# A change to a kernel

A Trainium2 kernel in raw Bass. Each change is traced through the code before it is run; then its result is given, and at the end why.

## The inputs

From the reference program:

~~~python
kernel_name = 'mk_perceiver_d1_seqx_r2_88ca54'
~~~

The reference program's inputs, by name, type and shape:

~~~text
x: float32 [8, 64, 512]
ctx_1024: float32 [8, 512, 512]
L0_xattn_w_cq: float32 [512]
L0_xattn_b_cq: float32 []
L0_xattn_w_c: float32 [512]
L0_xattn_b_c: float32 []
L0_xattn_w_q: float32 [512]
L0_xattn_b_q: float32 []
L0_xattn_W_l: float32 [512, 2048]
L0_xattn_b_l: float32 [512]
L0_attn_Wqkv_w: float32 [1536, 512]
L0_attn_Wqkv_b: float32 [1536]
L0_attn_conv_w: float32 [512, 512, 3]
L0_attn_conv_b: float32 [512]
L0_attn_out_w: float32 [512, 512]
L0_attn_out_b: float32 [512]
L0_ffn_gate_w: float32 [14, 512]
L0_ffn_w1: float32 [14, 512, 1024]
L0_ffn_b1: float32 [14, 1024]
L0_ffn_w2: float32 [14, 1024, 512]
L0_ffn_b2: float32 [14, 512]
~~~

## The kernel

This version passes the check below. Parts that the changes do not touch are left out, as marked.

~~~python
from contextlib import ExitStack
import concourse.bass as bass
from concourse import mybir
F32 = mybir.dt.float32
F32R = mybir.dt.float32r
I32 = mybir.dt.int32
U32 = mybir.dt.uint32
BF16 = mybir.dt.bfloat16
ALU = mybir.AluOpType
ACT = mybir.ActivationFunctionType
AX = mybir.AxisListType
P = 128
B, S = 8, 64
D = 512
# ... lines 15 to 17 left out
NT = N // P
# ... lines 19 to 22 left out
MAX_BLOCKS = E + (2 * N - 1) // P + 1
# ... lines 24 to 35 left out
def perceiver_kernel(nc, t, out):
    ctx = ExitStack()
    with ctx:
# ... lines 39 to 50 left out
        before = sb("before", [P, P])
# ... lines 52 to 65 left out
        b2_sb, b2_r = overlaid("b2_sb", "b2_r", [ROWS3, D])
        x_res = sb("x_res", [P, NT, D])
        cn, cn_hi = overlaid("cn", "cn_hi", [P, NT, D])
# ... lines 69 to 93 left out
        got = wqkv_flat[:, 0:2 * NT * D].rearrange("p (t c d) -> p t c d", t=NT, c=2)
        c_flat = c_raw[:, :, :].rearrange("p k n -> p (k n)")
        last_w, last_wT = (c_flat[:, at:at + 1024].rearrange("p (i t s) -> p i t s", i=2, t=NT) for at in (0, 1024))
# ... lines 97 to 120 left out
        ysb = A2[:, 5120:6144].rearrange("p (u d) -> p u d", u=2)
# ... lines 122 to 139 left out
        wtmp = sb("wtmp", [P, NT, E]); wselT = sb("wselT", [ROWS3, NT, P], F32R)
# ... lines 141 to 157 left out
                 [c_hi_flat[:, 0:F], c_hi_flat[:, F:2 * F],
                  w1_lo[:, 1, 2 * F:3 * F], w1_lo[:, 1, 3 * F:4 * F]]]
        ahead_raw = [[wqkv_flat[:, 0:F], wqkv_flat[:, F:2 * F], A2[:, 0:F], A2[:, F:2 * F]],
                     [c_raw_flat[:, 0:F], c_raw_flat[:, F:2 * F],
                      w1[:, 1, 2 * F:3 * F], w1[:, 1, 3 * F:4 * F]]]
        ahead_hi = [[wqkv_lo_flat[:, (2 + k) * F:(3 + k) * F] for k in range(KT)],
                    [w1_lo[:, 0, 0:F], w1_lo[:, 0, F:2 * F], w1_hi[:, 1, 2 * F:3 * F], w1_hi[:, 1, 3 * F:4 * F]]]
        wsel3 = att_f[:, 0:NT * ROWS3].rearrange("p (t e) -> p t e", t=NT)
        spread_rows = (attT[:, :, :], att[:, :].rearrange("p (t n) -> p t n", t=NT))
        slots_c = A2[:, 4096:4096 + 2 * (NT - 1) * E].rearrange("p (c t e) -> p c t e", c=2, t=NT - 1)
        bm, bv = (A2[:, at:at + OVER * E * MORE].rearrange("p (o i) -> p o i", o=OVER) for at in (6144, 6656))
        cnt = c2q[:, 3 * P:3 * P + NT * 2 * E].rearrange("p (t e) -> p t e", t=NT)
        blk_f = sb("blk_f", [P, 2, MAX_BLOCKS]); blk_i = sb("blk_i", [P, 2, MAX_BLOCKS], I32)
        steps = sb("steps", [P, 4])
        np_f = sb("np_f", [P, 4]); np_s = sb("np_s", [P, 2]); pairs_i = sb("pairs_i", [P, 2], I32)
        b1_sb = sb("b1_sb", [P, 2, FT])
        banks = ctx.enter_context(nc.psum_tensor("banks", [P, 8, 512], F32))
        pb = [banks[:, i, :] for i in range(8)]
        Z = pb[0:4]
        SC, TR, CQ, MI = pb[4:8]
        FB, PT, TB, PS, PO = pb[0:2], pb[2:4], pb[4], banks[:, 5:7, :], pb[7]
        LG = pb[6][:, 0:E]
        CNT = [pb[6][:, 32:32 + 2 * E]] + [pb[7][:, 0:2 * E]] * (NT - 1)
        HALF = (pb[4][:, 0:D // 2], pb[5][:, 0:D // 2])
        HP, HT, XT, YP = (pb[0:2], pb[2:4]), pb[4:6], pb[6], pb[7]
        XF = pb[2:4]
        x_in = [sem(f"x_in{n}") for n in range(NT)]
        qkv_high, qk_low, c_low = map(sem, ("qkv_high", "qk_low", "c_low"))
        wl_high, wl_low = sem("wl_high"), sem("wl_low")
        part_high = [sem(f"part_high{q}") for q in range(4)]; part_low = [sem(f"part_low{q}") for q in range(4)]
        conv_high, conv_low, pool_low, o_low = map(sem, ("conv_high", "conv_low", "pool_low", "o_low"))
        part_taken = sem("part_taken")
        q2c_taken, small_in = sem("q2c_taken"), sem("small_in")
        first_psum, zeros_ready = sem("first_psum"), sem("zeros_ready")
        wqkv_in, conv_in, wo_in, params_in = map(sem, ("wqkv_in", "conv_in", "wo_in", "params_in"))
        ctxT_in, ctxN_in = sem("ctxT_in"), sem("ctxN_in")
        wl_in = [sem(f"wl_in{i}") for i in range(4)]
        wl_first_in = [sem(f"wl_first_in{i}") for i in range(2)]
        w1_in, w2_in, b1_in = ([sem(f"{w}_in{u}") for u in range(2)] for w in ("w1", "w2", "b1"))
        consts, pool_step = sem("consts"), sem("pool_step")
        dve_step = sem("dve_step")
        normed, var_ready, root_ready = sem("normed"), sem("var_ready"), sem("root_ready")
        cT_psum, cT_ready, cw_ready = sem("cT_psum"), sem("cT_ready"), sem("cw_ready")
        s_psum, nmax_ready, exp_done, r_psum = map(sem, ("s_psum", "nmax_ready", "exp_done", "r_psum"))
        aT_psum, aT_ready, cq_psum, c2q_ready = map(sem, ("aT_psum", "aT_ready", "cq_psum", "c2q_ready"))
        c2qT_psum, c2qT_ready, cc_ready = map(sem, ("c2qT_psum", "c2qT_ready", "cc_ready"))
        m_ready, mT_psum, msub_ready, mexp_done = map(sem, ("m_ready", "mT_psum", "msub_ready", "mexp_done"))
        mn_ready, mn_psum, batt_ready, q2c_psum = map(sem, ("mn_ready", "mn_psum", "batt_ready", "q2c_psum"))
        cqT_ready, z_psum, pads_ready = sem("cqT_ready"), sem("z_psum"), sem("pads_ready")
        v_ready, fill_taken = sem("v_ready"), sem("fill_taken")
        filled = sem("filled")
        vx_in = [sem(f"vx_in{n}") for n in range(NT)]
# ... lines 210 to 214 left out
        before_ready, last_psum, last_taken = sem("before_ready"), sem("last_psum"), sem("last_taken")
# ... lines 216 to 226 left out
        hT_psum, gelu_done, y_psum = map(sem, ("hT_psum", "gelu_done", "y_psum"))
# ... lines 228 to 230 left out
        y_free = [sem(f"y_free{u}") for u in range(2)]
        y_gathered = [[sem(f"y_gathered{n}_{c}") for c in range(2)] for n in range(NT)]
        half_psum, half_taken = sem("half_psum"), sem("half_taken")
        clipped, out_stored = sem("clipped"), sem("out_stored")
        final_ready, final_last = sem("final_ready"), sem("final_last")
        block = ctx.enter_context(nc.Block())
        def tile(n):
            return slice(n * P, (n + 1) * P)
        def gate_bank(n):
            return pb[5] if n else TB
# ... lines 241 to 244 left out
        BEFORE = [("qk", 0, f) for f in range(0, 2 * KT, 2)]
# ... lines 246 to 250 left out
        def conv_half(i):
            return CONV_ORDER[i // 2], slice(2 * (i % 2), 2 * (i % 2) + 2), slice(
# ... lines 253 to 257 left out
        def sixth(i):
            return slice(D * i // 2, D * (i + 1) // 2)
        def sixth_hi(i):
            return qkv_hi[i // 2][:, :, D * (i % 2) // 2:D * (i % 2 + 1) // 2]
        def wl_half(i):
            at = KT * WL_ORDER[i // 2] + KT * (i % 2) // 2
            return slice(at, at + KT // 2)
# ... lines 265 to 273 left out
        def _(sp):
            def load_x(n):
                sp.dma_start(x_res[:, n, :], t["x"][tile(n), :]).then_inc(x_in[n], 16)
# ... lines 277 to 328 left out
            def load_half(b, half, arrived):
                u, at = b % 2, slice(2 * half * F, 2 * (half + 1) * F)
                sp.dma_start(w1[:, u, at].rearrange("p (k f) -> p k f", k=2),
                             t["w1"][b][:, 2 * half:2 * half + 2]) \
# ... lines 333 to 345 left out
            for u in range(2):
                sp.wait_ge(xT_psum, 3 + u)
                sp.dma_start(xg[:, u, :], rows_dram[(4 + u) * P:(5 + u) * P, :]).then_inc(xg_in[u], 16)
                sp.wait_ge(y_psum, 3 + u)
                sp.dma_start(w2[:, u, :].rearrange("p (k f) -> p k f", k=FT),
                             t["w2"][2 + u]).then_inc(w2_in[u], 16)
                sp.wait_ge(h_psum, 3 + u)
                sp.dma_start(w1[:, u, :].rearrange("p (k f) -> p k f", k=KT),
                             t["w1"][4 + u]).then_inc(w1_in[u], 16)
            pairs = pair_count(sp)
            def load_w2(b, u):
                e = expert_of(sp, b)
                sp.dma_start(w2[:, u, :].rearrange("p (k f) -> p k f", k=FT),
                             t["w2"][bass.ds(e, 1)].rearrange("o p k f -> p (o k) f")).then_inc(w2_in[u], 16)
            with sp.Fori(3, pairs) as i:
                for u in range(2):
                    sp.wait_ge(xT_psum, 2 * i + u - 1)
                    row = rows_of(sp, 2 * i + u)
                    sp.dma_start(xg[:, u, :], rows_dram.rearrange("(b p) d -> b p d", p=P)[bass.ds(row, 1)]
                                 .rearrange("o p d -> p (o d)")).then_inc(xg_in[u], 16)
                    sp.wait_ge(y_psum, 2 * i + u - 1)
                    load_w2(2 * i + u - 2, u)
                    e = expert_of(sp, 2 * i + u)
                    sp.wait_ge(h_psum, 2 * i + u - 1)
                    sp.dma_start(w1[:, u, :].rearrange("p (k f) -> p k f", k=KT),
# ... lines 371 to 386 stand in the diff
            def copy_cT(l, n):
                act.wait_ge(cT_psum, NT * l + n + 1)
                nc.scalar.activation((c_hi if l == 1 else cT)[:, :, tile(n)], turn_bank(l, n)[:, :].rearrange(
                    "p (k n) -> p k n", k=KT), ACT.Copy).then_inc(cT_ready, 1)
            def widen_first():
                act.wait_ge(small_in, 16)
                act.wait_ge(cT_ready, 1)
                for k in range(KT):
                    nc.scalar.activation(cwT[:, k, tile(0)], cT[:, k, tile(0)], ACT.Identity, bias=wq[:, k:k + 1],
                                         scale=wcq[:, k:k + 1]).then_inc(cw_ready, 1)
            def high_wl(i):
                act.wait_ge(wl_in[WL_ORDER[i // 2]] if i > 1 else wl_first_in[i], 16)
                nc.scalar.activation(wl_hi[:, wl_half(i), :], wl[:, wl_half(i), :], ACT.Copy).then_inc(wl_high, 1)
            def high_first():
                act.wait_ge(cT_psum, 1)
                nc.scalar.activation(pieces(0, 0)[:, 0], turn_bank(0, 0)[:, :].rearrange("p (k n) -> p k n", k=KT),
                                     ACT.Copy).then_inc(part_high[0], 1)
            def first_roots():
                act.wait_ge(var_ready, 1)
                nc.scalar.activation(steps[:, 0:1], eps[:, 0:1], ACT.Sqrt)
                act.wait_ge(var_ready, 2)
                nc.scalar.activation(sd[:, 0:1], mv[:, 0, 1:2], ACT.Sqrt, bias=eps[:, 0:1]).then_inc(root_ready, 1)
            def other_roots():
# ... lines 410 to 624 left out
            def high_w2(b, u, loaded):
                act.wait_ge(w2_in[u], loaded)
                for i in range(CH):
                    at = slice(2 * i * D, 2 * (i + 1) * D)
                    nc.scalar.activation(w2_hi[u][i], w2[:, u, at], ACT.Copy).then_inc(w2_high, 1)
            def store_first(b, u):
                act.wait_ge(y_taken, b + 2)
                act.dma_start(rows_dram[b * P:(b + 1) * P, :], ysb[:, u, :]).then_inc(y_free[u], 16)
            def store_y(b, u, turn=None):
                row = rows_of(act, b)
                if turn is not None:
                    act.wait_ge(y_psum, b + 3)
                    act.wait_ge(y_free[u], 16 * turn)
                    nc.scalar.activation(ysb[:, u, :], YP[:, :], ACT.Copy).then_inc(y_taken, 1)
                act.wait_ge(y_taken, b + 2)
                act.dma_start(rows_dram.rearrange("(b p) d -> b p d", p=P)[bass.ds(row, 1)]
                              .rearrange("o p d -> p (o d)"), ysb[:, u, :]).then_inc(y_free[u], 16)
# ... lines 642 to 667 left out
            last = act.value_load(pairs_i[0:1, 1:2], min_val=E // 2 - 1, max_val=MAX_BLOCKS // 2 - 1)
            gelu(2 * last + 1, 1, 16 * last + 16, True)
            act.wait_ge(y_free[1], 16 * last + 16)
            for c in range(2):
                act.wait_ge(half_psum, c + 1)
                nc.scalar.activation(ysb[:, 1, c * D // 2:(c + 1) * D // 2], HALF[c], ACT.Copy).then_inc(half_taken, 1)
                if c == 0:
                    act.wait_ge(lastT_psum, 2)
                    nc.scalar.activation(last_wT[:, 1], XT[:, :].rearrange("p (t n) -> p t n", t=NT),
                                         ACT.Copy).then_inc(half_taken, 1)
        @block.gpsimd
        def _(pool):
# ... lines 680 to 701 left out
            nc.gpsimd.memset(b2_r[:, :].bitcast(F32), 0.0).then_inc(zero_made, 1)
# ... lines 703 to 732 left out
                        nc.gpsimd.memset(o_lo[1][:, :, :, side:side + 1].bitcast(F32), 0.0).then_inc(pads_ready, 1)
                norm_probabilities(m)
            pool.wait_ge(rows_zeroed, 16)
            for n in range(NT):
                pool.wait_ge(slots_ready, n + 1)
                for c in range(2):
                    pool.indirect_dma_start(rows_dram, bass.IndirectOffsetOnAxis(ap=slot_i[:, c, n:n + 1], axis=0),
                                            cn[:, n, :], None).then_inc(scattered, 16)
            for u in range(2):
                nc.gpsimd.memset(ysb[:, u, :], 0.0).then_inc(y_free[u], 16)
            pairs = pair_count(pool)
            with pool.Fori(1, pairs) as i:
                for u in range(2):
                    e = expert_of(pool, 2 * i + u)
                    pool.wait_ge(gelu_done, 2 * i + u - 1)
                    pool.dma_start(b1_sb[:, u, :], t["b1T"][bass.ds(e, 1)].rearrange("o p f -> p (o f)")) \
                        .then_inc(b1_in[u], 16)
            pool.wait_ge(y_free[0], 16 * pairs)
            pool.sem_inc(gather_turn, 1)
            pool.wait_ge(y_free[1], 16 * pairs)
            pool.sem_inc(gather_turn, 1)
            for n in range(NT):
                for c in range(2):
# ... lines 756 to 762 stand in the diff
        @block.vector
        def _(dve):
            step = [0]
            def link(ins):
                step[0] += 1
                ins.then_inc(dve_step, 1)
                dve.wait_ge(dve_step, step[0])
            def variance(n):
                link(nc.vector.bn_stats(st[:, n, :], x_res[:, n, :]))
                nc.vector.bn_aggr(mv[:, n, :], st[:, n, :]).then_inc(var_ready, 1)
            def norm_by_root(n):
                dve.wait_ge(root_ready, 2 + n)
                link(nc.vector.reciprocal(rstd[:, n:n + 1], sd[:, n:n + 1]))
                nc.vector.tensor_scalar(cn[:, n, :], x_res[:, n, :], mv[:, n, 0:1], rstd[:, n:n + 1],
                                        ALU.subtract, ALU.mult).then_inc(normed, 1)
            def norm(n):
                link(nc.vector.bn_stats(st[:, n, :], x_res[:, n, :]))
                var, r, h = mv[:, n, 1:2], rstd[:, n:n + 1], sd[:, n:n + 1]
                link(nc.vector.bn_aggr(mv[:, n, :], st[:, n, :]))
                link(nc.vector.tensor_scalar(var, var, EPS, None, ALU.add))
                link(nc.vector.tensor_scalar(r.bitcast(I32), var.bitcast(I32), -0.5, 1597463007.0, ALU.mult, ALU.add))
                scale = 1.0
                for _ in range(3):
# ... lines 786 to 789 left out
                nc.vector.tensor_scalar(cn[:, n, :], x_res[:, n, :], mv[:, n, 0:1], r,
                                        ALU.subtract, ALU.mult).then_inc(normed, 1)
            def variance_first():
# ... lines 793 to 795 left out
                link(nc.vector.bn_stats(st[:, 0, :], x_res[:, 0, :]))
                nc.vector.bn_aggr(mv[:, 0, :], st[:, 0, :]).then_inc(var_ready, 1)
            def variance_others():
                for n in range(1, NT):
                    dve.wait_ge(x_in[n], 16)
                    link(nc.vector.bn_stats(st[:, n, :], x_res[:, n, :]))
# ... lines 802 to 805 left out
            def normalise(n):
                nc.vector.tensor_scalar(cn[:, n, :], x_res[:, n, :], mv[:, n, 0:1], rstd[:, n:n + 1],
# ... lines 808 to 812 left out
            def widen(n):
                dve.wait_ge(cT_ready, n + 1)
                for k in range(KT):
                    nc.vector.tensor_scalar(cwT[:, k, tile(n)], cT[:, k, tile(n)], wcq[:, k:k + 1], wq[:, k:k + 1],
                                            ALU.mult, ALU.add).then_inc(cw_ready, 1)
# ... lines 818 to 821 left out
            def token_sums(n):
                dve.wait_ge(r_psum, n + 1)
                dve.wait_ge(nmax_ready, n + 1)
                link(nc.vector.scalar_tensor_tensor(msum[:, n:n + 1], nmax[:, n:n + 1], -1.0, MI[:, 0:1],
                                                    ALU.mult, ALU.add))
                nc.vector.tensor_scalar(msum[:, n:n + 1], msum[:, n:n + 1], bsum[:, 0:1], None, ALU.add) \
# ... lines 828 to 834 left out
            def token_shares(n):
# ... lines 836 to 838 left out
                link(nc.vector.tensor_reduce(msb[:, :], mT[:, :, :], AX.X, ALU.add))
# ... lines 840 to 878 left out
            def add_z(n):
                dve.wait_ge(z_psum, n + 1)
                link(nc.vector.tensor_tensor(x_res[:, n, :], Z[n][:, :], x_res[:, n, :], ALU.add))
# ... lines 882 to 886 left out
            def add_bias(n):
                dve.wait_ge(normed, n + 1)
                link(nc.vector.tensor_tensor(x_res[:, n, :], x_res[:, n, :], bl_row[:, :], ALU.add))
            def split_b2():
                low, spare = b2_sb[32:32 + E, :], c_hi[32:32 + E, 0, :]
                link(nc.vector.tensor_copy(spare, low))
                link(nc.vector.tensor_tensor(b2_r[32:32 + E, :], low, spare.bitcast(F32), ALU.subtract))
                for at in (0, 64):
                    link(nc.vector.tensor_copy(b2_r[at:at + E, :], b2_sb[at:at + E, :]))
# ... lines 896 to 907 left out
            link(nc.vector.tensor_reduce(bsum[:, :], scal[:, :], AX.X, ALU.add))
# ... lines 909 to 968 left out
            link(nc.vector.tensor_scalar(beyond[:, :], expert_row[:, :], float(P * (MORE - 1)), float(P * (E - 1)),
                                         ALU.mult, ALU.add))
# ... lines 971 to 983 left out
            def sums(m):
# ... lines 985 to 987 left out
                link(nc.vector.tensor_reduce(hsum[:, m % 2, :], prb[:, m % 2], AX.X, ALU.add))
                nc.vector.reciprocal(hrec[:, m % 2, :], hsum[:, m % 2, :]).then_inc(hrec_ready, 1)
            def take_out(m):
                n = m % NT
                dve.wait_ge(o_psum, 2 * m + 2)
                for w in range(2):
# ... lines 994 to 999 left out
                    nc.vector.tensor_tensor(dst, src, bias, ALU.add).then_inc(o_ready, 1)
                if m >= NT:
                    return
                for w in range(2):
                    dve.wait_ge(o_ready, 2 * m + w + 1)
                    for hp in range(2):
                        k, b = w + 2 * hp, 2 * (n % 2)
                        at = 2 * P * w + P * hp
                        nc.vector.scalar_tensor_tensor(
# ... lines 1009 to 1011 left out
                            o_hi[:, k, 2 * n:2 * n + 2, 1:S + 1].bitcast(F32), ALU.add, ALU.subtract).then_inc(o_low, 1)
# ... lines 1013 to 1017 left out
            def add_out_bias(n):
                dve.wait_ge(normed, 2 * NT)
                link(nc.vector.tensor_tensor(x_res[:, n, :], x_res[:, n, :], ob_row[:, :], ALU.add))
            def finish(n):
                dve.wait_ge(out_psum, n + 1)
                nc.vector.tensor_tensor(x_res[:, n, :], pb[(len(FILLS) + n) % 2][:, :], x_res[:, n, :], ALU.add) \
# ... lines 1024 to 1029 left out
            def choose(n):
# ... lines 1031 to 1036 left out
                nc.vector.tensor_tensor(sel[:, n, :], oh[:, 0, n, :], oh[:, 1, n, :], ALU.add).then_inc(sel_ready, 1)
            def after_choice(n):
                nc.vector.tensor_scalar(lneg[:, n:n + 1], top[:, n, 0:1], -1.0, None, ALU.mult).then_inc(top_ready, 1)
                if n + 1 < NT:
                    dve.wait_ge(sel_ready, n + 1)
                    if n == 0:
                        ins = nc.vector.tensor_copy(sel_before[:, 1, :], sel[:, 0, :])
                    else:
                        ins = nc.vector.tensor_tensor(sel_before[:, n + 1, :], sel_before[:, n, :], sel[:, n, :],
                                                      ALU.add)
                    ins.then_inc(before_ready, 1)
                    dve.wait_ge(before_ready, n + 1)
# ... lines 1049 to 1052 left out
            def spread(n):
                link(nc.vector.scalar_tensor_tensor(rank[:, :], cnt[:, n, 0:2], 1.0, sel[:, n, 0:2],
                                                    ALU.add, ALU.mult))
                for e in range(2):
                    nc.vector.tensor_scalar(spread_rows[e][:, n, :], slot_row[:, :], rank[:, e:e + 1], None,
                                            ALU.is_equal).then_inc(spread_ready, 1)
                dve.wait_ge(spread_ready, 2 * n + 2)
            def place(n):
                pos = cnt[:, n, 0:E]
                link(nc.vector.scalar_tensor_tensor(far[:, :], pos, float(P), beyond[:, :], ALU.is_ge, ALU.mult))
                link(nc.vector.tensor_tensor(slot[:, :], pos, offset[:, :], ALU.add))
                link(nc.vector.tensor_tensor(slot[:, :], slot[:, :], far[:, :], ALU.add))
                link(nc.vector.tensor_tensor(slot_c[:, :, :], oh[:, :, n, :],
                                             slot[:, :].unsqueeze(1).to_broadcast([P, 2, E]), ALU.mult))
                link(nc.vector.tensor_reduce(slot_k[:, :, n], slot_c[:, :, :], AX.X, ALU.add))
                nc.vector.tensor_copy(slot_i[:, :, n], slot_k[:, :, n]).then_inc(slots_ready, 1)
            def place_rest():
                rest = slice(1, NT)
# ... lines 1071 to 1076 left out
                link(nc.vector.tensor_tensor(b, pos, offset[:, :].unsqueeze(1).to_broadcast(per), ALU.add))
                link(nc.vector.tensor_tensor(b, b, a, ALU.add))
                link(nc.vector.tensor_tensor(slots_c, oh[:, :, rest, :],
                                             b.unsqueeze(1).to_broadcast([P, 2, NT - 1, E]), ALU.mult))
                link(nc.vector.tensor_reduce(slot_k[:, :, rest], slots_c, AX.X, ALU.add))
                nc.vector.tensor_copy(slot_i[:, :, rest], slot_k[:, :, rest]).then_inc(slots_ready, NT - 1)
            def list_blocks():
# ... lines 1084 to 1087 left out
                link(nc.vector.tensor_tensor_scan(flat[0], ones[:, :], flat[1], 0.0, ALU.mult, ALU.add))
# ... lines 1089 to 1091 left out
                link(nc.vector.tensor_reduce(np_s[:, 0:1], np_f[:, :], AX.X, ALU.add))
                link(nc.vector.tensor_scalar(np_s[:, 1:2], np_s[:, 0:1], float(E // 2 - 1), None, ALU.add))
                link(nc.vector.tensor_scalar(np_s[:, 0:1], np_s[:, 0:1], float(E // 2), None, ALU.add))
# ... lines 1095 to 1098 left out
                for i in range(2):
                    link(nc.vector.tensor_tensor(bv, bm, flat[3 + i].unsqueeze(1).to_broadcast([P, OVER, E * MORE]),
                                                 ALU.mult))
                    link(nc.vector.tensor_reduce(blk_f[:, i, E:MAX_BLOCKS], bv, AX.X, ALU.add))
                link(nc.vector.tensor_scalar(blk_f[:, 1, E:MAX_BLOCKS], blk_f[:, 1, E:MAX_BLOCKS], -1.0,
                                             float(ROW_BLOCKS - 1), ALU.mult, ALU.add))
# ... lines 1105 to 1107 left out
            def find_last():
                dve.wait_ge(blocks_ready, 1)
                for c in range(2):
# ... lines 1111 to 1115 left out
                    link(nc.vector.tensor_reduce(base, steps[:, :], AX.X, ALU.add))
                    link(nc.vector.tensor_scalar(base, base, float(P), float(P * first - 1), ALU.mult, ALU.add))
            def last_places():
# ... lines 1119 to 1129 left out
                link(nc.vector.tensor_tensor(lpos[:, :, :], rel[:, :, 0], rel[:, :, 1], ALU.add))
                link(nc.vector.tensor_tensor(lw[:, :, :], ww[:, :, 0], ww[:, :, 1], ALU.add))
                link(nc.vector.tensor_tensor(wgot[:, :, :], shares, ww[:, 0], ALU.subtract))
                link(nc.vector.tensor_tensor(wgot[:, :, :], wgot[:, :, :], ww[:, 1], ALU.subtract))
            def split_lo(b, u, parts, done=0):
                for i, k in enumerate(parts):
                    dve.wait_ge(hi_ready, KT * b + done + i + 1)
                    part = slice(k * F, (k + 1) * F)
                    nc.vector.tensor_tensor(w1_lo[:, u, part], w1[:, u, part], w1_hi[:, u, part].bitcast(F32),
                                            ALU.subtract).then_inc(lo_ready, 1)
            def split_lo_ahead(b, parts):
                for k in parts:
                    dve.wait_ge(hi_ready, KT * b + k + 1)
                    nc.vector.tensor_tensor(ahead[b][k], ahead_raw[b][k], ahead_hi[b][k].bitcast(F32),
                                            ALU.subtract).then_inc(lo_ready, 1)
# ... lines 1145 to 1177 left out
            split_lo_ahead(0, range(2))
            take_out(3)
            softmax(4)
            split_lo_ahead(0, range(2, 3))
            sums(4)
            softmax(5)
            sums(5)
            take_out(4)
            softmax(6)
            split_lo_ahead(0, range(3, KT))
            sums(6)
            finish(0)
            take_out(5)
            norm(0)
            softmax(7)
            finish(1)
            take_out(6)
            sums(7)
            take_logits(0)
            variance(1)
            choose(0)
            after_choice(0)
            norm_by_root(1)
# ... lines 1201 to 1208 stand in the diff
            after_choice(1)
            place(0)
# ... lines 1211 to 1232 stand in the diff
                if not isinstance(b, int) or b:
                    dve.wait_ge(hT_psum, b)
                for c in range(2):
                    nc.vector.tensor_copy(hpre[:, c * 512:(c + 1) * 512], HP[u][c][:, :]).then_inc(hpre_ready, 1)
            def routing_shares():
                dve.wait_ge(lexp_done, 2 * NT)
                link(nc.vector.reciprocal(lsum[:, :], lsum[:, :]))
                link(nc.vector.tensor_tensor(top2[:, :, :], top2[:, :, :], lsum[:, :].unsqueeze(2)
                                             .to_broadcast([P, NT, 2]), ALU.mult))
                link(nc.vector.tensor_reduce(wsum[:, :], top2[:, :, :], AX.X, ALU.add))
                link(nc.vector.tensor_scalar(wsum[:, :], wsum[:, :], 1e-10, None, ALU.max))
                link(nc.vector.reciprocal(wsum[:, :], wsum[:, :]))
                link(nc.vector.tensor_tensor(wk[:, :, :], top2[:, :, :], wsum[:, :].unsqueeze(2)
                                             .to_broadcast([P, NT, 2]), ALU.mult))
                link(nc.vector.tensor_tensor(wtmp[:, :, :], oh[:, 0], wk[:, :, 0:1].to_broadcast([P, NT, E]), ALU.mult))
                link(nc.vector.tensor_tensor(wsel[:, :, :], oh[:, 1], wk[:, :, 1:2].to_broadcast([P, NT, E]), ALU.mult))
                link(nc.vector.memset(wsel3, 0.0))
                for at in (0, 32, 64):
                    ins = nc.vector.tensor_tensor(wsel3[:, :, at:at + E], wsel[:, :, :], wtmp[:, :, :], ALU.add)
                    if at < 64:
                        link(ins)
                ins.then_inc(wsel_ready, 1)
            def low_w2(b, u):
                for i in range(CH):
                    dve.wait_ge(w2_high, CH * b + i + 1)
                    at = slice(2 * i * D, 2 * (i + 1) * D)
# ... lines 1259 to 1264 left out
            def take_y(b, u, turn):
                dve.wait_ge(y_psum, b + 3)
                dve.wait_ge(y_free[u], 16 * turn)
                nc.vector.tensor_copy(ysb[:, u, :], YP[:, :]).then_inc(y_taken, 1)
# ... lines 1269 to 1283 left out
            link(nc.vector.tensor_copy(wselT[:, :, :], turned))
            nc.vector.tensor_tensor(wselT[64:ROWS3, :, :], turned[64:ROWS3], wselT[64:ROWS3, :, :].bitcast(F32),
# ... lines 1286 to 1288 left out
            low_w2(2, 0)
            low_h(2, 0)
            take_h(3, 1)
            pairs = pair_count(dve)
            with dve.Fori(2, pairs) as i:
                for u in range(2):
                    take_xT(2 * i + u, u)
                    split_lo(2 * i + u, u, range(KT))
                    low_w2(2 * i + u - 1, 1 - u)
                    low_h(2 * i + u - 1, 1 - u)
                    take_h(2 * i + u, u)
            last = dve.value_load(pairs_i[0:1, 1:2], min_val=E // 2 - 1, max_val=MAX_BLOCKS // 2 - 1)
            find_last()
            last_places()
            dve.wait_ge(y_psum, 2 * last + 2)
            for i in range(2):
                for n in range(NT):
                    ins = nc.vector.tensor_scalar(last_w[:, i, n, :], slot_row[:, :], lpos[:, i, n:n + 1],
                                                  lw[:, i, n:n + 1], ALU.is_equal, ALU.mult)
                ins.then_inc(last_ready, 1)
            take_y(2 * last, 0, last + 1)
            dve.wait_ge(lastT_psum, 1)
            nc.vector.tensor_copy(last_wT[:, 0], XT[:, :].rearrange("p (t n) -> p t n", t=NT)).then_inc(last_taken, 1)
            def add_gathered(n, c):
# ... lines 1313 to 1332 stand in the diff
            def transposes(bank, src):
                for k in range(KT):
                    ins = nc.tensor.transpose(bank[:, tile(k)], src[:, tile(k)], ident[:, :])
                return ins
            def turn_normed(l, n):
                pe.wait_ge(normed, NT * l + n + 1)
                transposes(turn_bank(l, n), cn[:, n, :]).then_inc(cT_psum, 1)
            def scores(n):
                pe.wait_ge(cw_ready, KT * (n + 1))
                pe.wait_ge(ctxT_in, 32 * (n + 1))
                if n:
                    pe.wait_ge(exp_done, n)
                for k in range(KT):
                    for j in range(2):
                        ins = mm(SC[S * j:S * (j + 1), :], cwT[:, k, n * P + S * j:n * P + S * (j + 1)],
                                 ctxT[:, j, k, :], start=(k == 0), stop=(k == KT - 1))
                ins.then_inc(s_psum, 1)
            def project(n, part, ks=range(KT)):
                pe.wait_ge(part_high[part], n + 1)
                high, low = pieces(part, n)[:, 0], pieces(part, n)[:, 1]
                if n == 0 and part == 0:
                    pe.wait_ge(wl_low, 1)
                    for k in range(2):
                        mm(Z[0][:, :], high[:, k, :], wl_hi[:, k, :], start=(k == 0), stop=False)
# ... lines 1357 to 1407 left out
            def batch_sums(n):
                pe.wait_ge(batt_ready, 2 * n + 2)
                for k in range(KT):
                    ins = mm(MI[:, Q2C + 2 * k:Q2C + 2 * k + 2], cn[:, n, tile(k)], batt[:, n, :],
# ... lines 1412 to 1478 left out
            def fill(*slot, parts=(0, 1)):
# ... lines 1480 to 1487 left out
                if what == "qk":
                    pe.wait_ge(cT_ready, NT + 2 * n + 2)
                    pe.wait_ge(qk_low, slot[2] // 2 + 1)
                    tokens = slice(2 * P * n, 2 * P * (n + 1))
# ... lines 1492 to 1513 left out
            def scores(m, half):
                n = m % NT
                if half == 0:
                    if m:
                        pe.wait_ge(sub_ready, m)
                    if m >= NT:
                        last = ("conv", n // 2, KT - 1)
                    else:
                        last = BEFORE[-1] if n < 2 else ("qk", 1, 6)
                    pe.wait_ge(fill_taken, piece(*last) + 1)
                    for b in range(2):
                        mm(PS[:, b, :], ident_bf[:, :], causal_bf[:, :, :].rearrange("p h k -> p (h k)"),
                           start=True, stop=False, skip_group_check=True)
                else:
                    pe.wait_ge(half_scored, m + 1)
                for c in range(KT):
                    for b in range(2):
                        r = 2 * half + b
                        for j in range(2):
                            rows = slice(DH * r, DH * (r + 1))
                            cols = slice(n * P + S * j, n * P + S * (j + 1))
                            at = 2 * P * half + S * c
                            ins = mm(PS[S * j:S * (j + 1), b, at:at + S], qT[rows, c, cols],
                                     kT[rows, c, cols], start=False, stop=True, skip_group_check=True)
                ins.then_inc(sc_psum if half else half_scored, 1)
# ... lines 1539 to 1569 left out
            def out_project(n, half):
                g = len(FILLS) + n
                if half == 0:
# ... lines 1573 to 1579 left out
                for k in range(half * KT // 2, (half + 1) * KT // 2):
                    ins = mm(FB[g % 2][:, :], cT[:, k, tile(n)], wo[:, k, :], start=(k == 0), stop=(k == KT - 1))
                if half:
                    ins.then_inc(out_psum, 1)
            def turn_gate(n):
# ... lines 1585 to 1590 left out
                transposes(gate_bank(n), cn[:, n, :]).then_inc(cT_psum, 1)
# ... lines 1592 to 1650 left out
            def dispatch(n, e):
                pe.wait_ge(spread_ready, 2 * n + e + 1)
                if n == 0 and e == 0:
                    pe.wait_ge(pT_ready, 4 * NT)
                    for i in range(2):
                        mm(XF[i][:, :], zero_bf[:, :], causal_bf[:, :, :].rearrange("p h k -> p (h k)"),
                           start=True, stop=False, skip_group_check=True)
                for k in range(KT):
                    ins = mm(XF[e][:, tile(k)], cn[:, n, tile(k)], spread_rows[e][:, n, :],
                             start=False, stop=(n == NT - 1), skip_group_check=True)
                if n == NT - 1:
                    ins.then_inc(xT_psum, 1)
# ... lines 1663 to 1674 left out
            scores(6, 1)
            values(5)
            out_project(0, 0)
            out_project(0, 1)
            outputs(5)
            scores(7, 0)
            out_project(1, 0)
            scores(7, 1)
            values(6)
            turn_gate(0)
            out_project(1, 1)
            outputs(6)
            gate_logits(0)
            out_project(2, 0)
            out_project(2, 1)
            values(7)
            turn_gate(1)
            counts(0)
            outputs(7)
            gate_logits(1)
            out_project(3, 0)
            out_project(3, 1)
            turn_gate(2)
# ... lines 1698 to 1711 stand in the diff
            def turn_x(b, u, loaded):
                pe.wait_ge(xg_in[u], loaded)
                pe.wait_ge(xT_ready, b)
                transposes(XT, xg[:, u, :]).then_inc(xT_psum, 1)
            def hidden(b, u, order=range(KT), done=0):
                pe.wait_ge(xT_ready, b + 1)
                if not isinstance(b, int) or b >= 2:
                    pe.wait_ge(hpre_ready, 2 * b - 2)
                first = isinstance(b, int) and b < 2
                for i, k in enumerate(order):
                    i += done
                    pe.wait_ge(lo_ready, KT * b + i + 1)
                    part = slice(k * F, (k + 1) * F)
                    high = ahead_hi[b][k] if first else w1_hi[:, u, part]
                    low = ahead[b][k] if first else w1_lo[:, u, part]
                    for c in range(2):
                        at = slice(c * 512, (c + 1) * 512)
                        mm(HP[u][c][:, :], xr[:, 0, u, k, :], high[:, at], start=(i == 0), stop=False)
                        mm(HP[u][c][:, :], xr[:, 0, u, k, :], low[:, at], start=False, stop=False)
                        ins = mm(HP[u][c][:, :], xr[:, 1, u, k, :], high[:, at], start=False,
                                 stop=(i == KT - 1))
                if done + len(order) == KT:
                    ins.then_inc(h_psum, 1)
# ... lines 1735 to 1742 left out
            def output(b, u, loaded, between=None):
# ... lines 1744 to 1755 left out
                ins.then_inc(y_psum, 1)
            def split_output(onto, b, u, at, width, between=None):
# ... lines 1758 to 1762 left out
                for f in range(G):
                    if f % 2 == 0:
                        pe.wait_ge(w2_low, CH * b + f // 2 + 1)
                    cols = slice(f * D + at, f * D + at + width)
                    own = slice(f % 2 * D + at, f % 2 * D + at + width)
# ... lines 1768 to 1771 left out
            def hidden_first():
                pe.wait_ge(xT_hi, 1)
                for k in range(KT):
                    pe.wait_ge(lo_ready, k + 1)
                    for c in range(2):
                        at = slice(c * 512, (c + 1) * 512)
# ... lines 1778 to 1785 left out
            pe.sem_inc(y_psum, 2)
# ... lines 1787 to 1795 left out
            turn_x(3, 1, 16)
            output(1, 1, 16)
            turn_hidden(2)
            pe.wait_ge(wsel_ready, 1)
            pe.wait_ge(xT_ready, 4)
            for n in range(NT):
                ins = nc.tensor.transpose(XT[0:ROWS3, tile(n)], wsel3[:, n, :], ident[:, :])
            ins.then_inc(wselT_psum, 1)
            hidden(3, 1)
            pe.wait_ge(wselT_psum, 2)
            pairs = pair_count(pe)
            with pe.Fori(2, pairs) as i:
                for u in range(2):
                    turn_x(2 * i + u, u, 16 * i)
                    output(2 * i + u - 2, u, 16 * i)
                    turn_hidden(2 * i + u - 1)
                    hidden(2 * i + u, u)
            last = pe.value_load(pairs_i[0:1, 1:2], min_val=E // 2 - 1, max_val=MAX_BLOCKS // 2 - 1)
            output(2 * last, 0, 16 * last + 16, lambda: turn_hidden(2 * last + 1))
            def turn_last(i):
                pe.wait_ge(last_ready, i + 1)
                if i:
                    pe.wait_ge(last_taken, 1)
                for n in range(NT):
                    ins = nc.tensor.transpose(XT[:, tile(n)], last_w[:, i, n, :], ident[:, :])
                ins.then_inc(lastT_psum, 1)
            turn_last(0)
            for n in range(NT):
                mm(pb[n][:, :], wselT[:, n, :], b2_r[:, :], start=True, stop=False, skip_group_check=True)
            pe.wait_ge(gelu_done, 2 * last + 2)
            pe.wait_ge(w2_in[1], 16 * last + 16)
            for c in range(2):
                for f in range(FT):
                    at = f * D + c * D // 2
                    ins = mm(HALF[c], hT[:, 1, f, :], w2[:, 1, at:at + D // 2], start=(f == 0), stop=(f == FT - 1))
                ins.then_inc(half_psum, 1)
                if c == 0:
                    turn_last(1)
# ... lines 1834 to 1847 stand in the diff
           L0_attn_out_w, L0_attn_out_b, L0_ffn_gate_w, L0_ffn_w1, L0_ffn_b1, L0_ffn_w2, L0_ffn_b2):
    import numpy as np
    import concourse.bacc as bacc
    from concourse.bass_utils import run_bass_kernel_spmd
    def by_feature(v):
        return np.ascontiguousarray(np.asarray(v).reshape(-1, P).T)
    def by_partition(a):
        a = np.asarray(a)
        lead, (rows, cols) = a.shape[:-2], a.shape[-2:]
        return np.ascontiguousarray(np.swapaxes(a.reshape(*lead, rows // P, P, cols), -3, -2))
    laid = {
        "x": np.asarray(x).reshape(N, D),
        "ctx": by_partition(ctx_1024),
        "ctxT": by_partition(np.asarray(ctx_1024).transpose(0, 2, 1)),
        "small": np.concatenate(
            [by_feature(v) for v in (L0_xattn_w_cq, L0_xattn_w_q, L0_xattn_w_c, L0_attn_conv_b, L0_attn_Wqkv_b)] +
            [np.broadcast_to(np.asarray(v).reshape(1, 1), (P, 1)) for v in (L0_xattn_b_cq, L0_xattn_b_c, L0_xattn_b_q)] +
            [by_partition(np.asarray(L0_ffn_gate_w).T).reshape(P, KT * E)], axis=1),
        "wlT": np.asarray(L0_xattn_W_l).T, "b_l": np.asarray(L0_xattn_b_l).reshape(1, D),
        "wqkvT": by_partition(np.asarray(L0_attn_Wqkv_w).T),
        "convT": by_partition(np.asarray(L0_attn_conv_w).transpose(2, 1, 0).reshape(3 * D, D)),
        "woT": by_partition(np.asarray(L0_attn_out_w).T), "out_b": np.asarray(L0_attn_out_b).reshape(1, D),
        "w1": by_partition(L0_ffn_w1), "b1T": np.asarray(L0_ffn_b1).reshape(E, FT, P).transpose(0, 2, 1),
# ... lines 1871 to 1882 left out
~~~

## The check

Each version is built for the chip and then run in the instruction-level simulator with its race detector on. The run must end, and the outputs must be finite and agree with the reference within bounds. A version can fail by a data race, a semaphore race, a deadlock, NaN or inf, wrong values, a read of memory that it has not written, or a refusal by the build. The simulator fills memory that was never written with NaN and refuses most reads of bytes that still belong to an earlier tile.

## Change 1, to the kernel above

~~~diff
--- before.py
+++ after.py
@@ -371,16 +371,19 @@
                                  t["w1"][bass.ds(e, 1)].rearrange("o p k f -> p (o k) f")) \
                         .then_inc(w1_in[u], 16)
             last = sp.value_load(pairs_i[0:1, 1:2], min_val=E // 2 - 1, max_val=MAX_BLOCKS // 2 - 1)
-            for u in range(2):
-                sp.wait_ge(y_psum, 2 * last + u + 1)
-                load_w2(2 * last + u, u)
-            for n in range(NT):
-                if n < NT // 2:
-                    sp.wait_ge(final_ready, n + 1)
-                else:
-                    sp.wait_ge(final_last, n + 1 - NT // 2)
+            sp.wait_ge(y_psum, 2 * last + 1)
+            load_w2(2 * last, 0)
+            sp.wait_ge(y_psum, 2 * last + 2)
+            sp.wait_ge(y_free[1], 16 * last + 16)
+            load_w2(2 * last + 1, 1)
+            for n in range(NT - 1):
+                sp.wait_ge(final_ready, n + 1)
                 sp.dma_start(out[tile(n), :], got[:, n, 0, :]).then_inc(out_stored, 16)
-            sp.wait_ge(out_stored, 16 * NT)
+            for c in range(2):
+                sp.wait_ge(final_last, c + 1)
+                half = slice(c * D // 2, (c + 1) * D // 2)
+                sp.dma_start(out[tile(NT - 1), half], got[:, NT - 1, 0, half]).then_inc(out_stored, 16)
+            sp.wait_ge(out_stored, 16 * (NT + 1))
         @block.scalar
         def _(act):
             act.dma_start(small[:, :], t["small"]).then_inc(small_in, 16)
@@ -756,7 +759,7 @@
                     pool.indirect_dma_start(got[:, n, c, :], None, rows_dram,
                                             bass.IndirectOffsetOnAxis(ap=slot_i[:, c, n:n + 1], axis=0)) \
                         .then_inc(y_gathered[n][c], 16)
-            for n in range(NT // 2):
+            for n in range(NT - 1):
                 pool.wait_ge(clipped, n + 1)
                 nc.gpsimd.tensor_tensor(got[:, n, 0, :], got[:, n, 0, :], x_res[:, n, :], ALU.add) \
                     .then_inc(final_ready, 1)
@@ -1201,8 +1204,8 @@
             finish(2)
             take_counts(0)
             variance(2)
+            spread(0)
             take_out(7)
-            spread(0)
             take_logits(1)
             choose(1)
             norm_by_root(2)
@@ -1211,22 +1214,22 @@
             finish(3)
             variance(3)
             take_counts(1)
+            spread(1)
             norm_by_root(3)
             take_logits(2)
             choose(2)
             after_choice(2)
-            spread(1)
             take_counts(2)
             spread(2)
             take_logits(3)
             choose(3)
-            after_choice(3)
-            split_lo_ahead(1, range(1))
             take_counts(3)
             spread(3)
             take_xT(0, 0)
+            after_choice(3)
             place_rest()
             take_xT(1, 1)
+            split_lo_ahead(1, range(1))
             split_lo_ahead(1, range(1, KT))
             def take_h(b, u):
                 dve.wait_ge(h_psum, b + 1)
@@ -1313,20 +1316,22 @@
                 dve.wait_ge(y_gathered[n][c], 16)
                 link(nc.vector.scalar_tensor_tensor(cn[:, n, :], got[:, n, c, :], wgot[:, c, n:n + 1],
                                                     cn[:, n, :], ALU.mult, ALU.add))
-            def close(n):
-                y = got[:, n, 0, :]
-                dve.wait_ge(last_psum, n + 1)
-                link(nc.vector.tensor_tensor(y, pb[n][:, :], cn[:, n, :], ALU.add))
+            def close(n, at=slice(0, D), done=0):
+                y = got[:, n, 0, at]
+                dve.wait_ge(last_psum, n + done + 1)
+                link(nc.vector.tensor_tensor(y, pb[n][:, at], cn[:, n, at], ALU.add))
                 nc.vector.tensor_scalar(y, y, CLIP, -CLIP, ALU.min, ALU.max).then_inc(clipped, 1)
             for n in range(NT):
                 add_gathered(n, 0)
                 add_gathered(n, 1)
-            for n in range(NT):
+            for n in range(NT - 1):
                 close(n)
-                if n >= NT // 2:
-                    y = got[:, n, 0, :]
-                    dve.wait_ge(clipped, n + 1)
-                    nc.vector.tensor_tensor(y, y, x_res[:, n, :], ALU.add).then_inc(final_last, 1)
+            for c in range(2):
+                half = slice(c * D // 2, (c + 1) * D // 2)
+                close(NT - 1, half, c)
+                y = got[:, NT - 1, 0, half]
+                dve.wait_ge(clipped, NT + c)
+                nc.vector.tensor_tensor(y, y, x_res[:, NT - 1, half], ALU.add).then_inc(final_last, 1)
         @block.tensor
         def _(pe):
             mm = nc.tensor.matmul
@@ -1698,14 +1703,14 @@
             counts(1)
             dispatch(0, 0)
             gate_logits(2)
+            dispatch(0, 1)
             turn_gate(3)
-            dispatch(0, 1)
             counts(2)
+            dispatch(1, 0)
             gate_logits(3)
-            dispatch(1, 0)
             dispatch(1, 1)
+            dispatch(2, 0)
             counts(3)
-            dispatch(2, 0)
             dispatch(2, 1)
             dispatch(3, 0)
             dispatch(3, 1)
@@ -1834,14 +1839,20 @@
             pe.wait_ge(last_taken, 1)
             pe.wait_ge(y_taken, 2 * last + 2)
             for n in range(NT):
-                mm(pb[n][:, :], last_wT[:, 0, n, :], ysb[:, 0, :], start=False, stop=False, skip_group_check=True)
+                if n < NT - 1:
+                    mm(pb[n][:, :], last_wT[:, 0, n, :], ysb[:, 0, :], start=False, stop=False, skip_group_check=True)
                 for c in range(2):
+                    if n == NT - 1:
+                        half = slice(c * D // 2, (c + 1) * D // 2)
+                        mm(pb[n][:, half], last_wT[:, 0, n, :], ysb[:, 0, half], start=False, stop=False,
+                           skip_group_check=True)
                     if n == 0:
                         pe.wait_ge(half_taken, 2 + c)
                     half = slice(c * D // 2, (c + 1) * D // 2)
                     ins = mm(pb[n][:, half], last_wT[:, 1, n, :], ysb[:, 1, half], start=False, stop=True,
                              skip_group_check=True)
-                ins.then_inc(last_psum, 1)
+                    if n == NT - 1 or c:
+                        ins.then_inc(last_psum, 1)
 _NAMES = ["x", "ctx", "ctxT", "small", "wlT", "b_l", "wqkvT", "convT", "woT", "out_b", "w1", "b1T", "w2", "b2"]
 def kernel(x, ctx_1024, L0_xattn_w_cq, L0_xattn_b_cq, L0_xattn_w_c, L0_xattn_b_c, L0_xattn_w_q, L0_xattn_b_q,
            L0_xattn_W_l, L0_xattn_b_l, L0_attn_Wqkv_w, L0_attn_Wqkv_b, L0_attn_conv_w, L0_attn_conv_b,
~~~

### Trace

1. The hunks, in order.
- SP tail: `load_w2(2*last+1, 1)` gains a wait on `y_free[1]`. Tiles 0..NT-2 are stored on `final_ready`, the last tile in two halves on `final_last`; `out_stored` goes to `16*(NT+1)`.
- Pool: the residual add runs over `range(NT-1)`; touches `clipped`, `final_ready`, `got`, `x_res`.
- DVE order 1: `spread(0)` moves before `take_out(7)`; touches `spread_rows`, `rank`.
- DVE order 2: `spread(1)` moves earlier; `after_choice(3)` and `split_lo_ahead(1, range(1))` move later.
- DVE tail: `close` takes a column slice; the last tile is closed in halves; touches `last_psum`, `clipped`, `final_last`, `pb[n]`.
- PE order: `dispatch` calls move ahead of `turn_gate(3)`, `gate_logits(3)`, `counts(3)`.
- PE tail: matmuls of the last tile into `pb[NT-1]` are split by half; `last_psum` gains an increment.

2. Sizes. B*S = 512 tokens over P = 128 gives NT = 4, which agrees with `dispatch(3, ·)` and `finish(3)`. D = 512 fp32 is 2 KiB a partition. `banks` is `[P, 8, 512]` F32, so `pb[3]` is exactly one bank; the halves are columns 0:256 and 256:512, both on partitions 0..127.

3. Can the new SP wait `y_free[1] >= 16*last+16` be met? Pool's memset gives 16 first, and each store of slot 1 adds 16. ACT already waits on `act.wait_ge(y_free[1], 16 * last + 16)` before copying `HALF`, so the value is reached by the store of block 2*last-1. `store_y` for that block waits on `y_psum >= b+3 = 2*last+2`, the value SP itself waits for one line earlier. The `w2_in[1] >= 16*last+16` wait on PE comes after `output(2*last, 0, ...)`, and block 2*last-1 left PE earlier. The place where ACT calls `store_y` is left out; no printed line makes it wait on this load. No cycle shows.

4. Counters of the tail, run by hand.
- `last_psum`: n=0,1,2 increment at c=1 only, giving 1,2,3; n=3 increments at c=0 (4) and c=1 (5). `close(n)` waits 1,2,3; `close(3, half, 0)` waits 4; `close(3, half, 1)` waits 5.
- `clipped`: 1,2,3 from the full closes, 4 and 5 from the halves. Pool waits 1,2,3; DVE waits `NT + c` = 4, 5.
- `final_ready` reaches 3, `final_last` reaches 2; SP issues 3 + 2 = 5 stores, 80 = 16*(4+1).
Every wait has one producer and an exact count.

5. Does `spread(0)` before `take_out(7)` overwrite live data? It writes `attT[:, 0, :]` and the first 128 columns of `att`, buffers of the cross-attention stage, and reads `cnt[:, 0, 0:2]` and `sel[:, 0, 0:2]`, written by `take_counts(0)` and `choose(0)`, both still earlier. The printed part of `take_out(7)` waits on `o_psum`, writes `dst`, and returns since 7 >= NT. The definition of `dst` is left out. `spread(0)` holds no wait on PE, so no deadlock arises here.

6. `spread(1)` after `take_counts(1)`: `sel[:, 1]` comes from `choose(1)`, and `after_choice(1)` with `dve.wait_ge(sel_ready, 2)` stands before it. `spread_ready` still climbs 2, 4, 6, 8 in tile order, and `rank` is protected by the closing `dve.wait_ge(spread_ready, 2 * n + 2)`.

7. Does moving `after_choice(3)` drop a wait that `spread(3)` or `place_rest` needs? For n=3, `n + 1 < NT` is false, so it only writes `lneg[:, 3]` and increments `top_ready`. It holds no wait to lose. The consumer of `top_ready` is not printed; `routing_shares` waits on `lexp_done` later than the new position. `split_lo_ahead(1, range(1))` now directly precedes `range(1, KT)`, so `lo_ready` counts 5..8 in order, and `take_xT(0, 0)` and `take_xT(1, 1)` depend on `xT_psum` from `dispatch(3, e)`, which needs only `spread_ready`.

8. PE against DVE for cycles. `dispatch(0,1)` needs `spread_ready` 2, given early. `dispatch(1,0)` needs 3: `spread(1)` follows `take_counts(1)`, fed by `counts(1)`, earlier on PE. `turn_gate(3)` needs `norm_by_root(3)`, which follows `spread(1)` without waiting on later PE work. `dispatch(2,0)` needs 5: `spread(2)` follows `take_counts(2)`, fed by `counts(2)`, which precedes it. `counts(3)` needs `choose(3)`, fed by `gate_logits(3)`, earlier. Both orders interleave to the end. `XF` stays in banks 2 and 3, apart from banks 4 to 7 of the gate work.

9. Accumulation in `pb[3]`. The group opens with `mm(pb[n][:, :], wselT..., start=True)` over all 512 columns. The four half matmuls have `start=False`, so each adds on columns whose bits are set. `ysb[:, 1, half]` is covered by the `half_taken` waits 2 and 3 at n=0. The sums are unchanged.

10. Can DVE read bank 3 while PE writes it? The PE sequence for n=3:
- mm A: `pb[3][:, 0:256]` with `last_wT[:, 0]`.
- mm B: `pb[3][:, 0:256]` with `last_wT[:, 1]`, increments `last_psum` to 4.
- mm C: `pb[3][:, 256:512]`, no wait, since `if n == 0` guards the only wait in the loop.
- mm D: `pb[3][:, 256:512]`, increments `last_psum` to 5.
DVE `close(3, 0:256, 0)` waits for 4 only, then runs `tensor_tensor(y, pb[3][:, 0:256], ...)`. Its next wait on PE, for 5, comes after this read. PE waits on nothing DVE does after the read: `last_taken` and `y_taken` were met before the loop. So the read of columns 0:256 is unordered with C and D.

11. Does the column split make that safe? The Trainium skill, "PSUM — Partial Sum Buffer", states that two engines on one bank and quadrant at once collide even at disjoint columns, that this raises an error with wrong reads, and that guards go by bank and quadrant, not by address. Both accesses span all four quadrants of bank 3. In the passing code the increment for tile n followed its last write to `pb[n]`, and later matmuls went to another bank; the existing halves `HALF` sit in banks 4 and 5. The new split has neither property. On a given run DVE may arrive late, held by `y_gathered` or earlier closes, but no semaphore edge joins the read to C and D.

12. Remaining tail accesses. Pool adds on `got[:, 0..2, 0, :]` after `clipped`; DVE works on `got[:, 3, 0, half]`; the stores read each piece after its own counter. The first half's store reads columns 0:256 while DVE writes 256:512 of SBUF, disjoint bytes. The half stores name disjoint columns of `out`.

13. Weighing. Counts match, no cycle shows, and values are preserved. The one fault is structural on every schedule: the VectorE read of `pb[3][:, 0:256]` after `last_psum` = 4 is unordered against matmuls C and D into the same bank. The residual doubt is whether the detector tracks by bank or by byte. The forecast is a data race in the form of a PSUM bank conflict.

Verdict before the run: it fails with a data race (chance of passing: 14 in 100).

### Result

The version failed with a data race.

~~~text
PsumBankConflict: PSUM bank conflict (core 0): DVE READ(banks) and the earlier PE WRITE(banks) both use PSUM bank 3, partitions 0-31, and nothing orders them: the earlier instruction is PE instruction #2365 and engine DVE is only synchronized with PE instructions through #2363.
Prior Instruction I-4572 :  PE Matmult out=[dt.float32@banks_set+1792:[[4096, 128], [1, 256]]] in=[dt.float32@A2_set+5888:[[8256, 128], [1, 256]], dt.float32@c_raw_set+1920:[[2048, 128], [1, 128]]] start_tensor_calc=False stop_tensor_calc=True tile_size=(128, 128) tile_position=(0, 0)  update:S[last_psum]++1
Current Instruction I-2122 : DVE TensorTensor wait:S[last_psum]>=4 out=[dt.float32@wqkv_set+3072:[[6144, 128], [1, 256]]] in=[dt.float32@banks_set+1536:[[4096, 128], [1, 256]], dt.float32@cn_set+1536:[[2048, 128], [1, 256]]] op=AluOpType.add  update:S[dve_step]++1
~~~

## Trying a fix

Steps 10 and 11 found it: DVE's read at `last_psum` 4 is synchronized through PE #2363, matmul B, while #2365 is D, at `banks` column 1792 of bank 3. The second half needs its own bank; `YP`, bank 7, is free after `y_taken` reaches `2 * last + 2`.

~~~diff
--- before.py
+++ after.py
@@ -1320,5 +1320,5 @@
                 y = got[:, n, 0, at]
                 dve.wait_ge(last_psum, n + done + 1)
-                link(nc.vector.tensor_tensor(y, pb[n][:, at], cn[:, n, at], ALU.add))
+                link(nc.vector.tensor_tensor(y, (YP if done else pb[n])[:, at], cn[:, n, at], ALU.add))
                 nc.vector.tensor_scalar(y, y, CLIP, -CLIP, ALU.min, ALU.max).then_inc(clipped, 1)
             for n in range(NT):
@@ -1843,12 +1843,16 @@
                     mm(pb[n][:, :], last_wT[:, 0, n, :], ysb[:, 0, :], start=False, stop=False, skip_group_check=True)
                 for c in range(2):
+                    bank = YP if n == NT - 1 and c else pb[n]
                     if n == NT - 1:
                         half = slice(c * D // 2, (c + 1) * D // 2)
-                        mm(pb[n][:, half], last_wT[:, 0, n, :], ysb[:, 0, half], start=False, stop=False,
+                        if c:
+                            mm(bank[:, half], wselT[:, n, :], b2_r[:, half], start=True, stop=False,
+                               skip_group_check=True)
+                        mm(bank[:, half], last_wT[:, 0, n, :], ysb[:, 0, half], start=False, stop=False,
                            skip_group_check=True)
                     if n == 0:
                         pe.wait_ge(half_taken, 2 + c)
                     half = slice(c * D // 2, (c + 1) * D // 2)
-                    ins = mm(pb[n][:, half], last_wT[:, 1, n, :], ysb[:, 1, half], start=False, stop=True,
+                    ins = mm(bank[:, half], last_wT[:, 1, n, :], ysb[:, 1, half], start=False, stop=True,
                              skip_group_check=True)
                     if n == NT - 1 or c:
~~~

Bank 3 gets its last write before `last_psum` 4; the second half sums bias and both expert parts in bank 7, read at 5. The bias matmul there starts the group afresh, and no count changes. Bank 7's last reader is `take_y(2 * last, ...)`, which PE has awaited. The remaining risk is a left-out late use of bank 7 or a fault in the tail that the conflict hid; both look small. Chance of passing: 87 in 100.

The patched version passed the check.

The pass confirms that the shared bank was the fault; the patched version was not run on a chip. The patch cures it: the right half is summed and read in bank 7, and DVE's read of the left half may still overlap the right-half matmuls. It costs one extra bias matmul, while the full-width one still writes columns 256:512 of `pb[3]`, now unread; it could be narrowed. No run tested the other hunks alone.

## Why change 1 failed

The deciding rule is in the Trainium skill, "PSUM — Partial Sum Buffer": two engines are kept apart by bank and quadrant, and disjoint columns still collide. Before the change the increment of `last_psum` followed the last write to `pb[n]`, and the later matmuls went to other banks. A chip would be harmed whenever the two accesses overlap in time: the page gives status 1004 and wrong reads (not run).

The trace in hindsight. Steps 10 and 11 decided it and hold: the first found the unordered read, the second applied the bank and quadrant rule. The message settles the doubt of step 13: the detector tracks by bank, since columns 0:256 and 256:512 do not overlap. Steps 3, 5, 7 and 8 rested partly on left-out lines (the `store_y` calls, `dst`, the consumer of `top_ready`, the waits of `take_xT`, `counts` and `turn_gate`). The patched version keeps those reorders and the `y_free[1]` wait, which clears them for the simulator only.

To carry over. When a change signals part of a PSUM tile early so that another engine can start reading it, list the matmuls still to come after that increment and check that none writes the same bank and quadrant without first waiting for that read. Disjoint columns do not separate them.
